# A change to a kernel

A Trainium2 kernel in raw Bass. Each change is traced through the code before it is run; then its result is given, and at the end why.

## The inputs

From the reference program:

~~~python
kernel_name = 'mk_seq_preln_d1_jaxref_r4_531247'
_drawn_inputs = setup_inputs
def setup_inputs(seed: int=0):
    np.random.seed(seed)
    _w = jnp.asarray
    def _L0_attn_setup():
        import jax, jax.numpy as jnp
        import numpy as np
        D_MODEL = 256
        NHEAD = 16
        HEAD_DIM = D_MODEL // NHEAD
        key = jax.random.key(seed)
        ks = jax.random.split(key, 5)
        s = 1.0 / np.sqrt(D_MODEL)
        x = jax.random.normal(ks[0], (4, 512, D_MODEL), dtype=jnp.float32)
        W_qkv = jax.random.uniform(ks[1], (D_MODEL, 3 * D_MODEL), jnp.float32, -s, s)
        b_qkv = jax.random.uniform(ks[2], (3 * D_MODEL,), jnp.float32, -s, s)
        W_out = jax.random.uniform(ks[3], (D_MODEL, D_MODEL), jnp.float32, -s, s)
        b_out = jax.random.uniform(ks[4], (D_MODEL,), jnp.float32, -s, s)
        return {'x': x, 'W_qkv': W_qkv, 'b_qkv': b_qkv, 'W_out': W_out, 'b_out': b_out}
    _L0_attn_in = _L0_attn_setup()
    def _L0_ffn_setup():
        import jax, jax.numpy as jnp
        import numpy as np
        B, L, D, H, E, TOP_K = (4, 512, 256, 1024, 8, 2)
        LN_EPS = 1e-05
        key = jax.random.key(seed)
        ks = jax.random.split(key, 8)
        x = jax.random.normal(ks[0], (B, L, D), dtype=jnp.float32)
        gate_w = jax.random.normal(ks[1], (D, E), dtype=jnp.float32) / np.sqrt(D)
        w1 = jax.random.normal(ks[2], (E, D, H), dtype=jnp.float32) / np.sqrt(D)
        b1 = jnp.zeros((E, H), dtype=jnp.float32)
        w2 = jax.random.normal(ks[3], (E, H, D), dtype=jnp.float32) / np.sqrt(H)
        b2 = jnp.zeros((E, D), dtype=jnp.float32)
        gamma = jnp.ones((D,), dtype=jnp.float32)
        beta = jnp.zeros((D,), dtype=jnp.float32)
        return {'x': x, 'gate_w': gate_w, 'w1': w1, 'b1': b1, 'w2': w2, 'b2': b2, 'gamma': gamma, 'beta': beta}
    _L0_ffn_in = _L0_ffn_setup()
    _d = {'L0_attn_x': _L0_attn_in['x'], 'L0_attn_W_qkv': _L0_attn_in['W_qkv'], 'L0_attn_b_qkv': _L0_attn_in['b_qkv'], 'L0_attn_W_out': _L0_attn_in['W_out'], 'L0_attn_b_out': _L0_attn_in['b_out'], 'L0_ffn_gate_w': _L0_ffn_in['gate_w'], 'L0_ffn_w1': _L0_ffn_in['w1'], 'L0_ffn_b1': _L0_ffn_in['b1'], 'L0_ffn_w2': _L0_ffn_in['w2'], 'L0_ffn_b2': _L0_ffn_in['b2'], 'L0_ffn_gamma': _L0_ffn_in['gamma'], 'L0_ffn_beta': _L0_ffn_in['beta']}
    _x0 = _d['L0_attn_x']
    _d['L0_attn_x'] = jax.random.normal(jax.random.fold_in(jax.random.key(seed), 1), (8, 512, 256), dtype=_x0.dtype)
    del _x0
    return _d
def setup_inputs(seed=0):
    import zlib
    import numpy as np
    out = dict(_drawn_inputs(seed))
    spreads = {'L0_ffn_b1': (0.0, 0.314),
     'L0_ffn_b2': (0.0, 0.1),
     'L0_ffn_gamma': (1.0, 0.2),
     'L0_ffn_beta': (0.0, 0.1)}
    factors = {}
    for name, (base, spread) in spreads.items():
        noise = np.random.default_rng([zlib.crc32(name.encode()), seed]).standard_normal(out[name].shape)
        drawn = base * np.exp(spread * noise) if base else spread * noise
        out[name] = jnp.asarray(drawn.astype(out[name].dtype))
    for name, factor in factors.items():
        out[name] = (out[name] * factor).astype(out[name].dtype)
    return out
~~~

## The kernel

This version passes the check below. Parts that the changes do not touch are left out, as marked.

~~~python
import math
from contextlib import ExitStack
import concourse.bass as bass
import concourse.mybir as mybir
ALU = mybir.AluOpType
ACT = mybir.ActivationFunctionType
AX = mybir.AxisListType
F32 = mybir.dt.float32
F16 = mybir.dt.float16
BF16 = mybir.dt.bfloat16
I32 = mybir.dt.int32
P = 128
# ... lines 13 to 16 left out
        self.base, self.at, self.end = base, start, end
    def take(self, words, dt=F32, **dims):
        a, self.at = self.at, self.at + words
        assert self.at <= self.end, (self.at, self.end)
        v = self.base[:, a:a + words]
        if dt != F32:
            v = v.bitcast(dt)
        if dims:
            names = list(dims)
            v = v.rearrange(f"p ({' '.join(names)}) -> p {' '.join(names)}", **{k: dims[k] for k in names[1:]})
        return v
# ... lines 28 to 30 left out
    def wait_ge(self, sem, value):
        if value > self.past.get(sem, 0):
            self.past[sem] = value
            self.engine.wait_ge(sem, value)
class Steps:
    def __init__(self, sem):
        self.sem, self.count = sem, 0
# ... lines 38 to 41 left out
def build(nc, t):
    B, T, D = t["L0_attn_x"].shape
    E, _, F = t["L0_ffn_w1"].shape
    HD = 16
    H = D // HD
    SCALE = HD ** -0.5
    KC = D // P
    FC = F // P
    TT = T // P
    NT = B * TT
    N = B * T
    HG = 4
    NG = H // HG
# ... lines 55 to 62 left out
    ROW = D + E
    PAIR, HALF_ROWS = 2, P // 2
    HQ = HG // PAIR
    STACK, TOPS = 3 * HD, 2
    BITS, SHIFT = 11, 13
    EW = 2 * KC * F
    HALF = EW // 4
    LATE = 2
    MIDDLE = range(2, E - LATE)
    EARLY = B
    PARTS = []
    for batches in (B // 2, B * 3 // 4, B - 1, B):
        full = -((E * (TILE - 1) - batches * T * TOPK) // TILE) if batches < B else TILES
        first_tile = sum(n for _, n, _ in PARTS)
        PARTS.append((batches, full - first_tile, first_tile))
    PART_OF = [i for i, (_, n, _) in enumerate(PARTS) for _ in range(n)]
    LAST_PART = len(PARTS) - 1
    ctx = ExitStack()
    with ctx:
        sems = {}
        def sem(name):
            if name not in sems:
                sems[name] = ctx.enter_context(nc.semaphore(name))
            return sems[name]
# ... lines 87 to 93 stand in the diff
        acc_dram = t["out"]
        slots_dram = dram("slot_tokens", (E * N, 1), I32)
        late_dram = dram("late_weights", (6, P, 2, HALF), F16)
        weights = ctx.enter_context(nc.sbuf_tensor("weights", [P, E * EW], F32))
        WORDS = 20440
        arena = ctx.enter_context(nc.sbuf_tensor("arena", [P, WORDS], F32))
        banks = ctx.enter_context(nc.psum_tensor("banks", [P, 8, 512], F32))
        keep = Area(arena, 0, 3040)
        ident = keep.take(P)
        ident_h = keep.take(P // 2, F16)
# ... lines 104 to 107 left out
        gamma = keep.take(D)
        beta = keep.take(D)
        b_out = keep.take(D)
        w_out = keep.take(KC * D, k=KC, n=D)
        gate_w = keep.take(KC * E, k=KC, e=E)
        iota_16 = keep.take(P // 2, F16)
# ... lines 114 to 118 left out
        tops = keep.take(2 * E, m=2, e=E)
# ... lines 120 to 123 left out
        so_far = [keep.take(E) for _ in PARTS]
        slot_token = [keep.take(n * TC + LOCAL, I32) for _, n, _ in PARTS]
        b1_now = [keep.take(FC) for _ in range(2)]
        share = keep.take(TC * E, c=TC, e=E)
        weight = [keep.take(TC) for _ in range(2)]
        weight_u = [keep.take(TC) for _ in range(2)]
        HEAD = keep.at
# ... lines 131 to 136 left out
        a2 = Area(arena, HEAD, WORDS)
        lent = Area(weights, (E - LATE) * EW, E * EW)
        stacks = [[a2.take(HQ * T // 2, F16, h=HQ, t=T) for _ in range(2)] for _ in range(4)]
        q_st, k_st = [pair[0] for pair in stacks], [pair[1] for pair in stacks]
# ... lines 141 to 148 stand in the diff
        o_inverse = [a2.take(T) for _ in range(KC)]
        sums = [a2.take(HG * TT) for _ in range(2)]
        turned = a2.take(KC * T, k=KC, t=T)
        x2 = a2.take(TT * D, t=TT, d=D)
        rows = a2.take(TT * D, t=TT, d=D)
        W_AT = a2.at
        w_parts = a2.take(EW // 4, F16, s=2, w=F)
        w_high, w_low = w_parts[:, 0, :], w_parts[:, 1, :]
        w_raw = [a2.take(HALF), w_parts.rearrange("p s w -> p (s w)").bitcast(F32)]
        W_END = a2.at
        top = [a2.take(HG * TT, j=PAIR, h=HQ, t=TT) for _ in range(2)]
        top_small = a2.take(HG * TT, j=PAIR, h=HQ, t=TT)
        top_part = a2.take(TOPS * HG * TT // 2, F16, s=TOPS, j=PAIR, h=HQ, t=TT)
        top_T = a2.take(P // 2, F16)
        moments = a2.take(TT * 6, t=TT, s=6)
        mean_var = a2.take(TT * 2, t=TT, s=2)
        newton = [a2.take(2 * TT, n=2, t=TT) for _ in range(3)]
        shift = a2.take(2 * TT, n=2, t=TT)
        one_more = a2.take(TT)
        logit = a2.take(TT * E, t=TT, e=E)
        g1, g2 = a2.take(TT * E, t=TT, e=E), a2.take(TT * E, t=TT, e=E)
        first, second, gap, one, share_1 = (a2.take(TT) for _ in range(5))
        choice = a2.take(TT * TOPK * E, t=TT, k=TOPK, e=E)
        orders = a2.take(TT * TOPK, t=TT, k=TOPK)
        chosen = a2.take(TT * E // 2, BF16, t=TT, e=E)
        before = a2.take(TT * E, t=TT, e=E)
        by_choice = a2.take(TT * TOPK * E, t=TT, k=TOPK, e=E)
        rank, chunk, row_base, slot_at = (a2.take(TT * TOPK, dt, t=TT, k=TOPK) for dt in (F32, I32, F32, F32))
        slot_index = [a2.take(TT * TOPK, I32, t=TT, k=TOPK) for _ in range(2)]
        counts = a2.take((TT + 1) * E)
        shares = a2.take(TT * E, t=TT, e=E)
        a1 = Area(weights, MIDDLE.start * EW, MIDDLE.stop * EW)
        x_in = [a1.take(TT * D, t=TT, d=D) for _ in range(4)]
        x_norm = [a1.take(TT * D, t=TT, d=D) for _ in range(2)]
        x_T = [a1.take(KC * T, k=KC, t=T) for _ in range(2)]
        w_qkv = a1.take(KC * 3 * D, k=KC, n=3 * D)
# ... lines 185 to 192 stand in the diff
        a3 = Area(arena, W_AT, W_END)
        y = [a3.take(TC * D, c=TC, d=D) for _ in range(2)]
        left, tiles_int, first_chunk, source_chunk = (a3.take(E, dt) for dt in (F32, I32, I32, I32))
        tiles_e, ends, starts, ones_e, newly = (a3.take(E) for _ in range(5))
        ended = a3.take(max(n for _, n, _ in PARTS) * E, j=max(n for _, n, _ in PARTS), e=E)
        table = a3.take(2 * E * LOCAL, I32, e=E, c=2 * LOCAL)
        a4 = Area(arena, HEAD, STACKS_END)
        gathered = [a4.take(TC * ROW, c=TC, d=ROW) for _ in range(3)]
        assert a4.at <= HEAD + 2 * 2 * (HQ * T // 2)
        xt_high = [a4.take(KC * TILE // 2, F16, k=KC, s=TILE) for _ in range(2)]
        xt_low = [a4.take(KC * TILE // 2, F16, k=KC, s=TILE) for _ in range(2)]
        h_32 = [a4.take(2 * TILE, c=2, s=TILE) for _ in range(2)]
        a5 = Area(arena, STACKS_END, STACKS_END + HG * PT_LEN)
        h_high = a5.take(FC * TILE // 2, F16, c=FC, s=TILE)
        h_low = a5.take(FC * TILE // 2, F16, c=FC, s=TILE)
        b2_all = a5.take(E * D)
        weighed_b2 = [a5.take(TC * D, c=TC, d=D) for _ in range(2)]
        w_sb = weights[:, :].rearrange("p (e w) -> p e w", e=E)
        w_16 = weights[:, :].bitcast(F16).rearrange("p (e m k s w) -> p e m k s w", e=E, m=2, k=2, s=2)
        matrices = [(e_, m_) for e_ in [*range(E - LATE, E), *range(E - LATE)] for m_ in range(2)]
        pieces = [(e_, m_, k_) for e_ in range(E) for m_ in range(2) for k_ in range(2)]
        late_pieces = pieces[4 * (E - LATE):4 * (E - LATE) + LENT]
# ... lines 215 to 357 left out
        TURNS, O_BANK = (4, 5, 6), 7
# ... lines 359 to 376 left out
        for number, use in enumerate(uses):
            before_use[number] = last_in.get(bank_of[number])
            last_in[bank_of[number]] = number
            if before_use[number] is not None:
                assert place_of[uses[before_use[number]][1]] < place_of[use[0]], use
            elif bank_of[number] == O_BANK:
# ... lines 383 to 385 left out
        for number, use in enumerate(uses):
            first_use.setdefault(use[0], number)
        def turn_bank(number):
            return banks[:, bank_of[number], :]
        def turn_free(number):
            return sem(uses[before_use[number]][2]), uses[before_use[number]][3]
        def attention_left(bank):
            if bank in last_turn:
                return sem(uses[last_turn[bank]][2]), uses[last_turn[bank]][3]
            if bank == O_BANK:
                return sem("o_copied"), UNITS
            return sem("maxed"), M_SLOTS * UNITS
        def side_bank(stage, n):
            return turn_bank(side[(stage, n)][0])
        def side_out(stage, n):
            number = side[(stage, n)][0]
# ... lines 402 to 407 stand in the diff
            return M_SLOTS * u + slot
        def max_banks(u, slot):
            first_bank = 2 * (max_use(u, slot) % 2)
            return banks[:, first_bank:first_bank + 2, :]
        def over_tiles(vec):
            return vec.unsqueeze(1).broadcast_to([P, TT, vec.shape[1]])
        def column(c, n):
            return c.unsqueeze(2).broadcast_to([P, TT, n])
# ... lines 416 to 421 left out
        def tensor(pe):
            w = Once(pe)
            def turn(b):
                w.wait_ge(sem("consts"), 1)
                w.wait_ge(sem("normed"), b + 1)
                for k in range(KC):
                    if b > 0:
                        w.wait_ge(sem("v_added"), 2 * (b - 1) + k + 1)
                    for tt in range(TT):
                        m = pe.transpose(banks[:, (4, 7)[k], tt * P:(tt + 1) * P],
                                         x_norm[b % 2][:, tt, k * P:(k + 1) * P], ident)
                    m.then_inc(sem("x_turned"), 1)
            def project(b):
# ... lines 435 to 444 left out
                for c in range(2 * KC):
                    number = 2 * KC * b + c
                    bank = banks[:, 5 + c % 2, :]
                    if number >= 2:
                        w.wait_ge(sem("qk_full"), number - 1)
# ... lines 450 to 460 left out
            def take_side(stage, n):
                number = side[(stage, n)][0]
                if before_use[number] is not None:
                    w.wait_ge(*turn_free(number))
                elif bank_of[number] == O_BANK:
                    w.wait_ge(*attention_left(O_BANK))
# ... lines 467 to 472 left out
            def maxima_scores(u, slot, j):
                half = slice(HALF_ROWS * j, HALF_ROWS * j + STACK)
# ... lines 475 to 497 left out
            def scores_T(u, i, number):
                j, blocks = E_USES[i]
                half = slice(HALF_ROWS * j, HALF_ROWS * j + STACK + TOPS)
                if before_use[number] is not None:
                    w.wait_ge(*turn_free(number))
# ... lines 503 to 506 left out
            def combo(u, i):
                if i == 0:
                    w.wait_ge(sem("top_in"), 16 * PAIR * TOPS * (u + 1))
                number = first_use[("combo", (u, i))]
                later, slot = divmod(M_SLOTS * u + i + AHEAD, M_SLOTS)
                scores_T(u, 2 * i, number)
# ... lines 513 to 516 left out
                scores_T(u, 2 * i + 1, number + 1)
                if later < UNITS:
                    maxima_masks(later, slot)
            def turn_tops(bank):
                return pe.transpose(bank.bitcast(F16)[0:TOPS * HG * TT, 0:P],
                                    top_part.rearrange("p s j h t -> p (s j h t)"), ident_h)
            def first_top_turn():
                w.wait_ge(sem("top_split"), 1)
                w.wait_ge(sem("v_added"), 2 * B)
                turn_tops(banks[:, O_BANK, :]).then_inc(sem("first_top"), 1)
            def top_turn(u):
                w.wait_ge(sem("top_split"), u + 1)
                bank = take_side("top_turn", u)
                turn_tops(bank).then_inc(sem("side_made"), 1)
# ... lines 531 to 536 stand in the diff
                    else:
# ... lines 538 to 544 stand in the diff
            def out_proj(b, half):
                w.wait_ge(sem("o_divided"), KC * (b + 1))
                w.wait_ge(sem("vectors_in"), 96)
                bank = take_side("out_proj", (b, half))
                for s in range(2):
                    tt = 2 * half + s
                    for k in range(KC):
                        m = pe.matmul(bank[:, s * D:(s + 1) * D], o_inverse[k][:, tt * P:(tt + 1) * P], w_out[:, k, :],
# ... lines 553 to 591 left out
            def hidden(j, c2):
# ... lines 593 to 599 left out
                w.wait_ge(sem("late_in"), 16 * LENT)
# ... lines 601 to 635 left out
            w.wait_ge(sem("qk_full"), 2 * KC * B)
            w.wait_ge(sem("v_added"), 2 * B)
# ... lines 638 to 660 left out
        def scalar(act):
# ... lines 662 to 672 left out
            def normalise(b):
# ... lines 674 to 678 left out
                for tt in range(TT):
                    m = act.activation(x_norm[b % 2][:, tt, :], x_in[b % 4][:, tt, :], ACT.Identity,
                                       bias=newton_1[i % 2][3][:, col + tt:col + tt + 1],
                                       scale=newton_1[i % 2][1][:, col + tt:col + tt + 1])
                m.then_inc(sem("normed"), 1)
            def turn(b):
                if b >= 2:
                    w.wait_ge(sem("qk_made"), 2 * KC * (b - 1))
                for k in range(KC):
                    w.wait_ge(sem("x_turned"), 2 * b + k + 1)
                    act.copy(x_T[b % 2][:, k, :], banks[:, (4, 7)[k], :]).then_inc(sem("xT"), 1)
            def project(b):
                if 0 < b < B - 1:
                    normalise(b + 1)
                w.wait_ge(sem("qk_scales"), 1)
                for c in range(2 * KC):
# ... lines 695 to 703 stand in the diff
                    act.activation(qk_full[number % 2], banks[:, 5 + c % 2, :], ACT.Identity, bias=b_qk[:, c:c + 1],
                                   scale=scale).then_inc(sem("qk_full"), 1)
                    if b == 0 and c == 0:
                        normalise(1)
                    if c == 1 and b + 1 < B:
                        turn(b + 1)
                    if (b, c) == (B - 1, 2):
                        w.wait_ge(sem("first_top"), 1)
                        copy_tops(banks[:, O_BANK, :]).then_inc(sem("first_top_copied"), 1)
            def copy_tops(bank):
                return act.copy(top_T[0:TOPS * HG * TT, :], bank.bitcast(F16)[0:TOPS * HG * TT, 0:P])
            def exponentials(u, i):
                for s in range(2):
                    if u >= 2:
                        w.wait_ge(sem("weighed"), TT * (u - 1))
                    else:
                        w.wait_ge(sem("tops"), 2 * LATE)
# ... lines 721 to 723 left out
                    h, kt, _ = blocks[0]
                    if kt == 2:
                        act.activation(p_T[u % 2][:, j:HG:PAIR, 2 * T:PT_LEN], bank.rearrange("p (h c) -> p h c", h=2),
# ... lines 727 to 734 left out
            def copy_o(u):
# ... lines 736 to 738 left out
                act.copy(o_raw, banks[:, O_BANK, :]).then_inc(sem("o_copied"), 1)
# ... lines 740 to 762 left out
            def copy_out(b, half):
                w.wait_ge(sem("side_made"), side_made("out_proj", (b, half)))
                if b > 0:
                    w.wait_ge(sem("side_made"), side_made("gate", b - 1))
                act.copy(turned[:, half, :], side_bank("out_proj", (b, half))).then_inc(sem("act_freed"), 1)
# ... lines 768 to 785 left out
            def load_late(i, e_, m_, k_):
                w.wait_ge(sem("weighed"), TT * (UNITS - 1))
                w.wait_ge(sem("w_stored"), 32 * LENT)
# ... lines 789 to 797 left out
            def gelu(j, c2):
# ... lines 799 to 803 left out
                for c in range(2):
                    m = act.activation(h_32[r % 2][:, c, :], banks[:, 1 + c2, c * TILE:(c + 1) * TILE], ACT.Gelu,
                                       bias=b1_now[j % 2][:, 2 * c2 + c:2 * c2 + c + 1], scale=UNDO_1)
# ... lines 807 to 827 left out
            for stage, n in timetable:
# ... lines 829 to 845 left out
                    scale_sum(*n)
                elif stage == "gap_exp":
                    gap_exp(n)
                elif stage == "load_weights":
                    w.wait_ge(sem("qk_made"), 2 * KC * B)
# ... lines 851 to 857 stand in the diff
                    high_weights(n)
                elif stage == "load_late":
                    load_late(n, *splits[n])
                elif stage == "turn_high":
                    turn_high(n)
# ... lines 863 to 866 left out
        def vector(v):
            w = Once(v)
            own = Steps(sem("vector_steps"))
            def both(out, a, b, op):
                return v.scalar_tensor_tensor(out, a, 1.0, b, ALU.mult, op)
# ... lines 872 to 876 left out
            def rsqrt_step(step, s, y_, u_):
                if step == 0:
                    return v.tensor_scalar(y_.bitcast(I32), s.bitcast(I32), 1, None, ALU.logical_shift_right)
                if step == 1:
                    return v.tensor_scalar(y_.bitcast(I32), y_.bitcast(I32), -1.0, float(0x5F3759DF), ALU.mult, ALU.add)
# ... lines 882 to 919 left out
            def qk_scales_2():
                w.wait_ge(sem("qk_all"), 1)
                exponent, up = Q_TMP[:, 0:2].bitcast(I32), Q_TMP[:, 2:4].bitcast(I32)
                m = own.mark(v.scalar_tensor_tensor(Q_OWN[:, 0:2], Q_ALL[:, 0:2], float(D), Q_ALL[:, 2:4], ALU.mult,
                                                    ALU.add))
# ... lines 925 to 929 left out
                own.mark(v.tensor_scalar(up, exponent, -1.0, float(2 * 127 + BITS), ALU.mult, ALU.add))
                m = own.mark(v.tensor_scalar(exponent, exponent, float(-BITS), None, ALU.add))
# ... lines 932 to 936 left out
                for i in range(2):
                    m = v.tensor_scalar(b_qk[:, KC * i:KC * (i + 1)], b_qk[:, KC * i:KC * (i + 1)], Q_SCALE[:, i:i + 1],
                                        None, ALU.mult)
                m.then_inc(sem("qk_scales"), 1)
            def project(b, following):
                for half in range(2):
# ... lines 943 to 952 stand in the diff
                        next(following, None)
                    if b >= OPEN:
# ... lines 955 to 961 stand in the diff
                w.wait_ge(sem(f"w_in{m_}{e_}"), 16)
                v.tensor_reduce(tops[:, m_, e_:e_ + 1], w_sb[:, e_, m_ * EW // 2:(m_ + 1) * EW // 2], AX.X, ALU.max,
                                apply_absolute_value=True).then_inc(sem("tops"), 1)
            def find_scales():
                w.wait_ge(sem("vectors_in"), 96)
                w.wait_ge(sem("tops"), 2 * E)
                v.tensor_reduce(S_TMP[:, 0:2], tops, AX.X, ALU.max)
# ... lines 969 to 971 left out
            def find_scales_2():
                w.wait_ge(sem("all_tops"), 1)
                root = math.ceil(math.sqrt(D))
                m = own.mark(v.scalar_tensor_tensor(S_TOP[:, 2:3], S_TOP[:, 2:3], float(root), S_TOP[:, 3:4],
                                                    ALU.mult, ALU.add))
                w.wait_ge(own.sem, m)
                m = own.mark(v.scalar_tensor_tensor(S_TOP[:, 3:4], S_TOP[:, 2:3], float(D), S_TOP[:, 0:1],
                                                    ALU.mult, ALU.mult))
                w.wait_ge(own.sem, m)
                m = own.mark(both(S_TOP[:, 3:4], S_TOP[:, 3:4], S_TOP[:, 4:5], ALU.add))
# ... lines 982 to 1017 left out
            def add_out(b, half):
                w.wait_ge(sem("with_bias"), b + 1)
                w.wait_ge(*side_out("out_proj", (b, half)))
                own_x = x2[:, 2 * half:2 * half + 2, :]
                v.tensor_tensor(own_x, turned[:, half, :].rearrange("p (s d) -> p s d", s=2), own_x,
                                ALU.add).then_inc(sem("out_added"), 1)
# ... lines 1024 to 1042 left out
            def shifts(b):
# ... lines 1044 to 1046 left out
                v.tensor_scalar(one_more, newton[1][:, 0, :], 1.0, None, ALU.add).then_inc(sem("shifts"), 1)
            def gamma_last(b):
# ... lines 1049 to 1051 left out
                v.tensor_tensor(rows, rows, over_tiles(beta), ALU.add).then_inc(sem("beta_added"), 1)
            choose_at = [0]
            def choose(b, step):
                k, part = divmod(step, 6)
# ... lines 1056 to 1073 left out
            def gate_gap(b):
                w.wait_ge(own.sem, choose_at[0])
                both(gap, second, first, ALU.subtract).then_inc(sem("gap"), 1)
            def gate_weights(b, step):
# ... lines 1078 to 1080 left out
                else:
# ... lines 1082 to 1090 left out
                    elif step == 5:
                        if b > 0:
                            w.wait_ge(sem("shares_out"), 16 * b)
                        both(shares, g1, g2, ALU.add).then_inc(sem("shares"), 1)
# ... lines 1095 to 1098 left out
            def mark_chosen(b):
# ... lines 1100 to 1102 left out
                both(chosen, choice[:, :, 0, :], choice[:, :, 1, :], ALU.add).then_inc(sem("chosen"), 1)
            def rank_of(b, step):
                if step > 0:
                    w.wait_ge(own.sem, route_at[0])
                if step == 0:
# ... lines 1108 to 1116 left out
                    both(running, running, counts[:, TT * E:(TT + 1) * E], ALU.add).then_inc(sem("counted"), 1)
# ... lines 1118 to 1133 left out
                else:
                    if b >= 2:
                        w.wait_ge(sem(f"placed{b % 2}"), 16 * TT * TOPK * (b // 2))
                    v.scalar_tensor_tensor(slot_index[b % 2], chunk, float(1 - P * LOCAL), slot_at, ALU.mult,
                                           ALU.add).then_inc(sem("slots_known"), 1)
                    return
                route_at[0] = own.mark(i)
            def low_weights(i):
# ... lines 1142 to 1145 left out
                v.scalar_tensor_tensor(low, w_raw[raw_buffer[i]], SCALE_W[splits[i][1]], high, ALU.mult,
                                       ALU.subtract).then_inc(sem("w_low"), 1)
            laid_at = [0]
            def lay_out(i, step):
# ... lines 1150 to 1153 left out
                if step == 0:
                    w.wait_ge(own.sem, so_far_at[i])
                    w.wait_ge(sem("w_low"), W_SPLITS)
                    if i == 0:
                        own.mark(v.memset(ones_e, 1.0))
                        v.tensor_copy(table, spare_row[:, 0:1].unsqueeze(2).broadcast_to([P, E, 2 * LOCAL])).then_inc(
# ... lines 1160 to 1210 left out
            def stage_bias(j):
# ... lines 1212 to 1214 left out
                which = v.value_load(tile_of[0:1, j:j + 1], min_val=0, max_val=E - 1)
                v.tensor_copy(b1_now[j % 2], b1_sb.rearrange("p e c -> p (e c)")[:, bass.ds(which * FC, FC)]).then_inc(
                    sem("staged"), 1)
            def turn_low(j):
                s, g = j % 2, gathered[j % 3]
                w.wait_ge(sem("xt_high"), j + 1)
                v.scalar_tensor_tensor(xt_low[s], banks[:, 0, :].rearrange("p (k s) -> p k s", k=KC), SCALE_X, xt_high[s],
                                       ALU.mult, ALU.subtract).then_inc(sem("xt_low"), 1)
# ... lines 1223 to 1231 left out
                v.tensor_reduce(weight[s], share, AX.X, ALU.add).then_inc(sem("weight"), 1)
                w.wait_ge(sem("weight"), j + 1)
                v.tensor_scalar(weight_u[s], weight[s], UNDO_2, None, ALU.mult).then_inc(sem("weight_u"), 1)
            def split_hidden(j, c2):
# ... lines 1236 to 1243 left out
                v.scalar_tensor_tensor(h_low[:, 2 * c2:2 * c2 + 2, :], h_32[r % 2], SCALE_H,
                                       h_high[:, 2 * c2:2 * c2 + 2, :], ALU.mult, ALU.subtract).then_inc(sem("h_low"), 1)
# ... lines 1246 to 1324 left out
        def gpsimd(g):
# ... lines 1326 to 1339 left out
            g.affine_select(out=upper_b, in_=upper_b, compare_op=ALU.is_gt, fill=0.0, base=0, pattern=[[1, P]],
                            channel_multiplier=-1)
            g.iota(b_out[:, 0:P].bitcast(I32), [[1, P]], base=0, channel_multiplier=0)
            g.iota(b_out[:, P:P + E].bitcast(I32), [[-1, E]], base=E, channel_multiplier=0)
            g.iota(spare_row, [[0, LOCAL]], base=N, channel_multiplier=1)
# ... lines 1345 to 1353 stand in the diff
                    w.wait_ge(sem("side_made"), side_made("top_turn", u - 1))
                elif u == 1:
                    w.wait_ge(sem("first_top"), 1)
                m = own.mark(g.tensor_scalar(top_small, top[u % 2], 2.0 ** -SHIFT, None, ALU.mult))
                w.wait_ge(own.sem, m)
                m = own.mark(g.tensor_copy(top_part[:, 0], top_small))
                w.wait_ge(own.sem, m)
                g.tensor_tensor(top_part[:, 1], top_small, top_part[:, 0], ALU.subtract).then_inc(sem("top_split"), 1)
            def divide(b, k):
                for half in range(2):
                    w.wait_ge(sem(f"inverse_moved{half}"), 16 * (KC * b + k + 1))
                    w.wait_ge(sem(f"o_moved{half}"), 32 * (KC * b + k + 1))
                g.tensor_tensor(o_inverse[k], o_dense[k], o_inverse[k], ALU.mult).then_inc(sem("o_divided"), 1)
            def place(b, tt):
                w.wait_ge(sem("slots_known"), b + 1)
                w.wait_ge(sem("spare_slots"), 16)
                for i, (batches, _, _) in enumerate(PARTS):
# ... lines 1371 to 1376 left out
            def mask(u, part):
                p = p_T[u % 2]
                if part < 2:
                    w.wait_ge(sem("exped"), exp_use(u, 4 * part + 4))
# ... lines 1381 to 1407 left out
            def scatter(j):
                w.wait_ge(sem("y_made"), j + 1)
                w.wait_ge(sem("acc_out"), 16 * PARTS[PART_OF[j]][0])
                for c in range(TC):
                    if TC * j + c > 0:
                        w.wait_ge(sem("added"), 16 * (TC * j + c))
                    g.indirect_dma_start(
                        acc_dram[:, :], bass.IndirectOffsetOnAxis(slot_of(j, c), 0),
                        y[j % 2][:, c, :], None, compute_op=ALU.add).then_inc(sem("added"), 16)
            top_split(0)
            for stage, n in timetable:
# ... lines 1419 to 1430 left out
                elif stage == "with_bias":
                    w.wait_ge(sem("x_again"), 16 * (n + 1))
                    w.wait_ge(sem("vectors_in"), 96)
                    g.tensor_tensor(x2, x2, over_tiles(b_out), ALU.add).then_inc(sem("with_bias"), 1)
# ... lines 1435 to 1437 left out
                elif stage == "beta" and n < B - 2:
                    w.wait_ge(own.sem, m)
                    g.tensor_tensor(rows, rows, over_tiles(beta), ALU.add).then_inc(
# ... lines 1441 to 1445 left out
        def sync(sp):
            w = Once(sp)
            sp.dma_start(w_qkv, t["L0_attn_W_qkv"].rearrange("(k p) n -> p k n", p=P)).then_inc(sem("w_qkv_in"), 16)
            bias = t["L0_attn_b_qkv"]
            sp.dma_start(b_qk, bias[0:2 * D].rearrange("(c p) -> p c", p=P), allow_slow_non_contiguous=True).then_inc(
                sem("w_qkv_in"), 16)
            sp.dma_start(b_v, rows_of(bias[2 * D:3 * D])).then_inc(sem("w_qkv_in"), 16)
            w.wait_ge(sem("numbers"), 1)
            sp.dma_start(gamma, rows_of(t["L0_ffn_gamma"])).then_inc(sem("vectors_in"), 16)
            sp.dma_start(beta, rows_of(t["L0_ffn_beta"])).then_inc(sem("vectors_in"), 16)
            sp.dma_start(b_out, rows_of(t["L0_attn_b_out"])).then_inc(sem("vectors_in"), 16)
            sp.dma_start(w_out, t["L0_attn_W_out"].rearrange("(k p) n -> p k n", p=P)).then_inc(sem("vectors_in"), 16)
            sp.dma_start(gate_w, t["L0_ffn_gate_w"].rearrange("(k p) e -> p k e", p=P)).then_inc(sem("vectors_in"), 16)
            sp.dma_start(b1_sb, t["L0_ffn_b1"].rearrange("e (c p) -> p e c", p=P),
                         allow_slow_non_contiguous=True).then_inc(sem("vectors_in"), 16)
            sp.dma_start(slots_dram.rearrange("(e p c) o -> p e (c o)", e=E, p=P),
                         spare_row.unsqueeze(1).broadcast_to([P, E, LOCAL])).then_inc(sem("spare_slots"), 16)
            w.wait_ge(sem("rows_zero"), 1)
            sp.dma_start(rows_dram[N:N + P, 0:D], rows[:, 0, :]).then_inc(sem("spare_rows"), 16)
            sp.dma_start(rows_dram[N:N + P, D:ROW], rows[:, 1, 0:E]).then_inc(sem("spare_rows"), 16)
            for b in range(PARTS[0][0], B):
                sp.dma_start(rows_dram[b * T:(b + 1) * T, 0:D].rearrange("(t p) d -> p t d", p=P), rows).then_inc(
                    sem("spare_rows"), 16)
                sp.dma_start(rows_dram[b * T:(b + 1) * T, D:ROW].rearrange("(t p) e -> p t e", p=P),
                             rows[:, :, 0:E]).then_inc(sem("spare_rows"), 16)
            w.wait_ge(sem("spare_rows"), 32 * (B - PARTS[0][0] + 1))
            sp.dma_start(acc_dram[N:N + P, :], rows[:, 0, :]).then_inc(sem("spare_acc"), 16)
            def load_unit(u):
                b, g = divmod(u, NG)
                s = u % 4
# ... lines 1476 to 1483 stand in the diff
                        sp.dma_start(stack[here, :, :],
                                     qk_dram[which, b, g * HG + j:(g + 1) * HG:PAIR].rearrange("h s d t -> (s d) h t")
                                     ).then_inc(sem(f"qk_in{s}"), 16)
            def load_v(u):
                b, g = divmod(u, NG)
                if u >= 2:
# ... lines 1490 to 1498 stand in the diff
                    w.wait_ge(sem(f"o_moved{u % 2}"), 32 * (u // 2))
                sp.dma_start(o_dram[u % 2], o_raw).then_inc(sem("o_kept"), 16)
            def move_o(u):
                b, g = divmod(u, NG)
                k, half = divmod(g, 2)
# ... lines 1504 to 1508 left out
                heads = o_dram[u % 2].rearrange("(h s) t -> h s t", h=HG)
                sp.dma_start(o_dense[k][HG * HD * half:HG * HD * (half + 1), :], heads[:, 0:HD, :]).then_inc(
                    sem(f"o_moved{u % 2}"), 16)
                sp.dma_start(sums[u % 2], heads[:, HD, :].rearrange("h (a c) -> h a c", c=HG * TT)).then_inc(
                    sem(f"o_moved{u % 2}"), 16)
            def keep_inverse(u):
# ... lines 1515 to 1517 left out
                sp.dma_start(inverse_dram[u % 2].rearrange("h (a c) -> (h a) c", c=HG * TT), sums[u % 2]).then_inc(
                    sem(f"inverse_kept{u % 2}"), 16)
            def move_inverse(u):
                b, g = divmod(u, NG)
                k, half = divmod(g, 2)
# ... lines 1523 to 1525 left out
                sp.dma_start(o_inverse[k][HG * HD * half:HG * HD * (half + 1), :],
                             inverse_dram[u % 2].unsqueeze(1).broadcast_to([HG, HD, T])).then_inc(
                    sem(f"inverse_moved{u % 2}"), 16)
            def load_raw(i, e_, m_, k_):
                if raw_before[i] is not None:
                    w.wait_ge(sem("w_low"), raw_before[i] + 1)
                elif i > 0:
                    w.wait_ge(sem("w_stored"), 32 * LENT)
# ... lines 1534 to 1538 left out
            def store_weights(i):
                w.wait_ge(sem("w_low"), i + 1)
                for s_, part in enumerate(parts_of(i)):
                    sp.dma_start(late_dram[i, :, s_, :], part).then_inc(sem("w_stored"), 16)
            def load_again(b):
                if b > 0:
                    w.wait_ge(sem("acc_out"), 16 * b)
                sp.dma_start(x2, t["L0_attn_x"][b].rearrange("(t p) d -> p t d", p=P)).then_inc(sem("x_again"), 16)
            def load_table(i):
                batches = PARTS[i][0]
                for half in range(2):
                    w.wait_ge(sem(f"placed{half}"), 16 * TT * TOPK * ((batches + 1 - half) // 2))
# ... lines 1551 to 1553 left out
                sp.dma_start(table[:, :, 0:LOCAL], slots_dram.rearrange("(e p c) o -> p e (c o)", e=E, p=P)).then_inc(
                    sem("table_in"), 16)
            def top_in(u):
# ... lines 1557 to 1561 left out
                for s in range(TOPS):
                    for j in range(PAIR):
                        row, first_row = HALF_ROWS * j + STACK + s, (PAIR * s + j) * HQ * TT
                        sp.dma_start(q_st[u % 4][row:row + 1, :, :].rearrange("o h (t c) -> o (h t) c", c=P),
                                     top_T[first_row:first_row + HQ * TT, :]).then_inc(sem("top_in"), 16)
            for b in range(B):
                for c in range(2 * KC):
                    if c == 0:
# ... lines 1570 to 1581 stand in the diff
                    load_unit(b - 2)
                if b == 5:
                    load_v(0)
            for stage, n in timetable:
                if stage == "load_v":
# ... lines 1587 to 1605 left out
                elif stage == "b2":
                    w.wait_ge(sem("weighed"), TT * UNITS)
                    sp.dma_start(b2_all, rows_of(t["L0_ffn_b2"].rearrange("e d -> (e d)"))).then_inc(sem("b2_in"), 16)
# ... lines 1609 to 1618 left out
                elif stage == "acc_out":
                    w.wait_ge(sem("summed"), n + 1)
                    sp.dma_start(acc_dram[n * T:(n + 1) * T, :].rearrange("(t p) d -> p t d", p=P), x2).then_inc(
                        sem("acc_out"), 16)
            w.wait_ge(sem("added"), 16 * SC)
        block = ctx.enter_context(nc.Block())
# ... lines 1625 to 1645 left out
    got = run_bass_kernel_spmd(nc, [arrays], core_ids=[0])
    return got.results[0]["out"][:tokens].reshape(shape)
~~~

## The check

Each version is built for the chip and then run in the instruction-level simulator with its race detector on. The run must end, and the outputs must be finite and agree with the reference within bounds. A version can fail by a data race, a semaphore race, a deadlock, NaN or inf, wrong values, a read of memory that it has not written, or a refusal by the build. The simulator fills memory that was never written with NaN and refuses most reads of bytes that still belong to an earlier tile. The race detector takes semaphore waits and drains, with what follows from them, as order. Queue order serves between TensorE's matmuls and transposes, except in the row-tile case below; on another engine it does not order a compute instruction's write after an earlier compute instruction's read, whatever the distance. It also counts as data races, when nothing orders them, two engines on one PSUM bank and 32-partition quadrant, reads included; two matmuls from different row tiles of one tiling mode into one bank and quadrant; and two Pool instructions in which different Q7 cores both read or both write the same 16 partitions, the cores being counted from each operand's start partition. A wait on an engine's compute instruction covers its earlier compute instructions. Most reads of SBUF or PSUM bytes last written under another tensor's name are refused, padding included.

## Change 1, to the kernel above

~~~diff
--- before.py
+++ after.py
@@ -87,7 +87,7 @@
         def dram(name, shape, dt):
             return nc.dram_tensor(name, shape, dt).ap()
         qk_dram = dram("qk_parts", (2, B, H, 3, HD, T), F16)
-        v_dram = dram("v_rows", (B, T, H, 2 * HD), F32)
+        v_dram = dram("v_rows", (B, T, H, HD), F32)
         o_dram = dram("weighed_values", (2, P, T), F32)
         inverse_dram = dram("inverse_sums", (2, HG, T), F32)
         rows_dram = dram("token_rows", (N + P, ROW), F32)
@@ -141,8 +141,11 @@
         STACKS_END = a2.at
         PT_AT, PT_LEN = (0, 640, 1024, 512), TT * (TT + 1) // 2 * P
         p_T = [area.take(HG * PT_LEN, h=HG, c=PT_LEN) for area in (lent, a2)]
-        v_one = [area.take(TT * HG * 2 * HD, t=TT, h=HG, d=2 * HD) for area in (lent, a2)]
-        LENT = -(-(HG * PT_LEN + TT * HG * 2 * HD) // HALF)
+        V_WIDE = (HG + 1) * HD
+        V_LEN = TT * V_WIDE + (HG - 1) * HD
+        v_one = [area.take(V_LEN) for area in (lent, a2)]
+        v_blocks = [x[:, 0:TT * V_WIDE].rearrange("p (t d) -> p t d", t=TT) for x in v_one]
+        LENT = -(-(HG * PT_LEN + V_LEN) // HALF)
         assert LENT == late_dram.shape[0] and LENT * HALF == 3 * EW // 2
         o_raw = a2.take(T)
         o_dense = [a2.take(T) for _ in range(KC)]
@@ -185,8 +188,8 @@
         b_qk = a1.take(2 * KC)
         b_v = a1.take(D)
         qk_full = [a1.take(T) for _ in range(2)]
-        qk_part = [a1.take(2 * T // 2, F16, s=2, t=T) for _ in range(2 * KC)]
-        v_out = a1.take(2 * TT * D, t=TT, h=H, d=2 * HD)
+        qk_part = [[a1.take(2 * T // 2, F16, s=2, t=T) for _ in range(2 * KC)] for _ in range(2)]
+        v_out = a1.take(TT * D, t=TT, d=D)
         moments_1 = [a1.take(2 * TT * 6, t=2 * TT, s=6) for _ in range(2)]
         mean_var_1 = [a1.take(2 * TT * 2, t=2 * TT, s=2) for _ in range(2)]
         newton_1 = [[a1.take(2 * TT) for _ in range(4)] for _ in range(2)]
@@ -402,6 +405,11 @@
             return sem(uses[number][2]), uses[number][3]
         def side_made(stage, n):
             return side[(stage, n)][1]
+        def qk_stored(c, b):
+            return sem(f"qk_store{c}_{b % 2}"), 48 * (b // 2 + 1)
+        def v_and_ones(u, kt, h):
+            a, gap_ = kt * V_WIDE + h * HD, (HG - h) * HD
+            return v_one[u % 2][:, a:a + 2 * gap_].rearrange("p (s c) -> p s c", s=2)[:, :, 0:HD]
         def exp_use(u, i):
             return BANKS_A_UNIT * u + i
         def max_use(u, slot):
@@ -531,6 +539,7 @@
             def weigh(u, kt):
                 w.wait_ge(sem("masked"), 3 * u + (3 if kt == 2 else 2))
                 if kt == W_ORDER[0]:
+                    w.wait_ge(sem("ones_set"), 1)
                     w.wait_ge(sem(f"v_in{u % 2}"), 16 * (u // 2 + 1))
                     if u > 0:
                         w.wait_ge(sem("o_copied"), u)
@@ -538,7 +547,7 @@
                         w.wait_ge(sem("first_top_copied"), 1)
                 for h in range(HG):
                     a, width = PT_AT[kt], T - kt * P
-                    m = pe.matmul(banks[32 * h:32 * h + 32, O_BANK, kt * P:T], v_one[u % 2][:, kt, h, :],
+                    m = pe.matmul(banks[32 * h:32 * h + 32, O_BANK, kt * P:T], v_and_ones(u, kt, h),
                                   p_T[u % 2][:, h, a:a + width], start=(kt == W_ORDER[0]), stop=(kt == W_ORDER[-1]),
                                   tile_position=(0, 32 * h))
                 m.then_inc(sem("weighed"), 1)
@@ -695,9 +704,9 @@
                     number = 2 * KC * b + c
                     scale = Q_SCALE[:, c // KC:c // KC + 1]
                     w.wait_ge(sem("qk_made"), number + 1)
-                    if b > 0:
-                        w.wait_ge(sem(f"qk_store{c}"), 48 * b)
-                    act.activation(qk_part[c][:, 0, :], banks[:, 5 + c % 2, :], ACT.Identity, bias=b_qk[:, c:c + 1],
+                    if b >= 2:
+                        w.wait_ge(*qk_stored(c, b - 2))
+                    act.activation(qk_part[b % 2][c][:, 0, :], banks[:, 5 + c % 2, :], ACT.Identity, bias=b_qk[:, c:c + 1],
                                    scale=scale)
                     if number >= 2:
                         w.wait_ge(sem("qk_low"), number - 1)
@@ -851,7 +860,8 @@
                     w.wait_ge(sem("v_added"), 2 * B)
                     w.wait_ge(sem("qk_low"), 2 * KC * B)
                     for c in range(2 * KC):
-                        w.wait_ge(sem(f"qk_store{c}"), 48 * B)
+                        w.wait_ge(*qk_stored(c, B - 2))
+                        w.wait_ge(*qk_stored(c, B - 1))
                     w.wait_ge(sem("v_store"), 16 * B)
                     load_weights(*matrices[n])
                 elif stage == "high_weights":
@@ -943,10 +953,9 @@
                     w.wait_ge(sem("v_made"), 2 * b + half + 1)
                     if b > 0:
                         w.wait_ge(sem("v_store"), 16 * b)
-                    v.tensor_tensor(v_out[:, 2 * half:2 * half + 2, :, 0:HD],
-                                    banks[:, (4, 7)[half], :].rearrange("p (s h d) -> p s h d", s=2, h=H),
-                                    b_v.rearrange("p (h d) -> p h d", h=H).unsqueeze(1).broadcast_to([P, 2, H, HD]),
-                                    ALU.add).then_inc(sem("v_added"), 1)
+                    v.tensor_tensor(v_out[:, 2 * half:2 * half + 2, :],
+                                    banks[:, (4, 7)[half], :].rearrange("p (s d) -> p s d", s=2),
+                                    b_v.unsqueeze(1).broadcast_to([P, 2, D]), ALU.add).then_inc(sem("v_added"), 1)
                 for c in range(2 * KC):
                     number = 2 * KC * b + c
                     for _ in range(8):
@@ -955,7 +964,7 @@
                         for slot in opening[c]:
                             maxima(b - OPEN, slot)
                     w.wait_ge(sem("qk_full"), number + 1)
-                    both(qk_part[c][:, 1, :], qk_full[number % 2], qk_part[c][:, 0, :], ALU.subtract).then_inc(
+                    both(qk_part[b % 2][c][:, 1, :], qk_full[number % 2], qk_part[b % 2][c][:, 0, :], ALU.subtract).then_inc(
                         sem("qk_low"), 1)
             def magnitude(i):
                 e_, m_ = matrices[i]
@@ -1345,9 +1354,12 @@
             g.iota(token_of, [[P, NT]], base=0, channel_multiplier=1).then_inc(sem("consts"), 1)
             w.wait_ge(sem("qk_own"), 1)
             g.partition_all_reduce(Q_ALL, Q_OWN, P, bass.bass_isa.ReduceOp.max).then_inc(sem("qk_all"), 1)
+            g.memset(v_blocks[1][:, :, HG * HD:V_WIDE], 1.0)
             for s in range(4):
-                g.memset(k_st[s], float(2 ** SHIFT))
-            g.memset(v_out[:, :, :, HD:2 * HD], 1.0).then_inc(sem("memory_set"), 1)
+                m = g.memset(k_st[s], float(2 ** SHIFT))
+            m.then_inc(sem("memory_set"), 1)
+            w.wait_ge(sem("tops"), 2 * LATE)
+            g.memset(v_blocks[0][:, :, HG * HD:V_WIDE], 1.0).then_inc(sem("ones_set"), 1)
             def top_split(u):
                 w.wait_ge(sem("maxed"), M_SLOTS * (u + 1))
                 if u > 1:
@@ -1476,8 +1488,8 @@
                 if u >= 4:
                     w.wait_ge(sem("scored_T"), BANKS_A_UNIT * (u - 3))
                 w.wait_ge(sem("memory_set"), 1)
-                w.wait_ge(sem(f"qk_store{g // 2}"), 48 * (b + 1))
-                w.wait_ge(sem(f"qk_store{KC + g // 2}"), 48 * (b + 1))
+                w.wait_ge(*qk_stored(g // 2, b))
+                w.wait_ge(*qk_stored(KC + g // 2, b))
                 for j in range(PAIR):
                     here = slice(HALF_ROWS * j, HALF_ROWS * j + STACK)
                     for stack, which in ((q_st[s], 0), (k_st[s], 1)):
@@ -1490,9 +1502,9 @@
                     w.wait_ge(sem("weighed"), TT * (u - 1))
                 w.wait_ge(sem("v_store"), 16 * (b + 1))
                 w.wait_ge(sem("tops"), 2 * LATE)
-                sp.dma_start(v_one[u % 2].rearrange("p t h d -> p t (h d)"),
+                sp.dma_start(v_blocks[u % 2][:, :, 0:HG * HD],
                              v_dram[b].rearrange("(t p) h d -> p t (h d)", p=P)[
-                                 :, :, g * HG * 2 * HD:(g + 1) * HG * 2 * HD]).then_inc(sem(f"v_in{u % 2}"), 16)
+                                 :, :, g * HG * HD:(g + 1) * HG * HD]).then_inc(sem(f"v_in{u % 2}"), 16)
             def keep_o(u):
                 w.wait_ge(sem("o_copied"), u + 1)
                 if u >= 2:
@@ -1570,12 +1582,12 @@
                         w.wait_ge(sem("v_added"), 2 * b + 2)
                         w.wait_ge(sem("memory_set"), 1)
                         sp.dma_start(v_dram[b].rearrange("(t p) h d -> p t (h d)", p=P),
-                                     v_out.rearrange("p t h d -> p t (h d)")).then_inc(sem("v_store"), 16)
+                                     v_out).then_inc(sem("v_store"), 16)
                     w.wait_ge(sem("qk_low"), 2 * KC * b + c + 1)
                     which, head = c // KC, (c % KC) * (P // HD)
                     for block, part in enumerate(((0, 1, 0), (0, 0, 1))[which]):
-                        sp.dma_start(qk_dram[which, b, head:head + P // HD, block, :, :], qk_part[c][:, part, :]).then_inc(
-                            sem(f"qk_store{c}"), 16)
+                        sp.dma_start(qk_dram[which, b, head:head + P // HD, block, :, :], qk_part[b % 2][c][:, part, :]).then_inc(
+                            qk_stored(c, b)[0], 16)
                     if (b, c) == (B - 1, 2):
                         top_in(0)
                 if 2 <= b < 5:
~~~

### Trace

1. Diff in order.
- `v_dram` narrows to (B, T, H, HD).
- `v_one` becomes 368 flat words with the view `v_blocks`. `LENT` is recomputed.
- `qk_part` gets two parities. `v_out` loses its ones columns.
- `qk_stored` and `v_and_ones` are new.
- `weigh` gains a wait on `ones_set` and a new stationary operand.
- The scalar `project` waits only from b >= 2. `load_weights` waits on both parities.
- The vector V add and `both(...)` are re-indexed.
- Pool memsets: two into `v_blocks`, none into `v_out`. `memory_set` moves, and there is a new wait on `tops`.
- `load_unit`, `load_v`, the V store and the qk stores follow.

2. Sizes in the lent area. H=16, HG=4, TT=4, so V_WIDE=80 and V_LEN=320+48=368. p_T takes 4*1280=5120 words, and with v_one 5488 of 8192. LENT=ceil(5488/1024)=6, and 6*1024=6144=3*4096/2, so both asserts hold. In a2 everything after `v_one` moves down 144 words, so the arena gets emptier. a5 still ends at the end of `p_T[1]`, before `v_one[1]`.

3. Space in a1, limit 4*4096=16384 words. x_in 4096, x_norm 2048, x_T 2048, w_qkv 1536, b_qk 4, b_v 256, qk_full 1024, qk_part 8*512=4096, v_out 1024, moments_1 96, mean_var_1 32, newton_1 64. Sum: 16324. It fits by 60 words (240 bytes), and the `take` assert is satisfied.

4. Does the new operand address the right words? For kt=0, h=0: a=0, gap 64, slice 0:128, two rows starting at 0 and 64, 16 words each: V of head 0, then the ones. For kt=1, h=2: a=112, gap 32, starts 112 and 144=80+64. For kt=3, h=3: a=288, gap 16, starts 288 and 304. For kt=3, h=0: slice 240:368 ends exactly at V_LEN, but only 240:256 and 304:320 are read. The tail 320:368 is cut away by `[:, :, 0:HD]`. The stationary operand has 2*16=32 columns for 32 output partitions at column tile 32h. Partitions still come from dim 0, and the later dims are element steps inside a partition, as the Trainium skill's SBUF page requires. Output rows remain 16 values and 16 sums, so `heads[:, HD, :]` still finds the sum.

5. Who writes the ones before the read? `v_blocks[1]` is set by Pool ahead of `memory_set`; `v_blocks[0]` by the memset with `ones_set`. The tensor engine waits for `ones_set` >= 1 before the first weigh, and that wait covers the earlier Pool memset too. Each bank keeps its ones for 16 units. `load_v` writes only columns 0:64 of each 80-word row, so columns 64:80 survive. `load_late` overwrites the lent part only after weighed >= 4*31=124, when unit 30, the last even one, is finished. These disjoint interleaved fp32 words in SBUF are not a race. The names are `arena` and `weights`, the same as in the reads.

6. Can the memset of `v_blocks[0]` destroy expert 6 or 7 data still being read? Words 5120.. of the lent area lie in expert 7. The first four `matrices` are (6,0), (6,1), (7,0), (7,1). Pool waits `tops` >= 4; each `tops` increment comes from the reduce that follows a wait on `w_in`. Both the DMA write and the vector read are therefore ordered ahead. `load_v` relies on the same count.

7. Does that Pool wait close a cycle? Pool stands before `top_split(0)` until `tops` reaches 4. Sync already waits for that count inside `load_v(0)` at b=5, before its stores of b=6. In the version before, scalar `project(7)` needed 48*7 from those stores, so the vector engine must issue the four reduces before anything that needs `project(7)`. The vector order is not changed there. `top_split` is first needed by the tensor engine at (7, 1), in `first_top_turn`, and the Pool results needed earlier, `consts`, `qk_all` and `memory_set`, are issued before the wait. No cycle is formed.

8. Store counts. For c=0: b=0 brings sem `qk_store0_0` to 48, b=1 brings `_1` to 48, b=2 brings `_0` to 96, b=6 to 192, b=7 brings `_1` to 192. `qk_stored(c, b)` gives 48, 48, 96, 192, 192. Can b=2 increments meet the wait for 48? They are issued after `qk_low` of b=2, which follows `qk_full`, which follows the scalar's wait for 48. So the sem is at 48 before the next DMA on it starts, which is the separation the Trainium skill's DMA page wants for shared semaphores.

9. Buffer reuse. Scalar b=2 writes `qk_part[0][c][:, 0]` after all three b=0 stores. The vector writes part 1 only after `qk_full` number+1, behind that same wait. At b=1 the buffer is fresh, so the dropped wait guards nothing. `qk_full[number % 2]` keeps its wait on `qk_low`, and the PSUM bank keeps the tensor engine's wait on `qk_full`. At the end `load_weights` waits for 192 on every c and both parities, plus `qk_low`, `v_added` and `v_store` 128, before the middle experts overwrite a1. EARLY=8 matrices cover experts 6, 7, 0, 1 only, outside a1.

10. V path. The add has three operands of shape [128, 2, 256]: one PSUM input, one broadcast SBUF input. It still waits `v_store` 16*b. The store moves [128, 4, 256] both ways. The load takes g*64:(g+1)*64 of 256 into [128, 4, 64]. `load_v` waits `v_store` 16*(b+1) and, for u >= 2, weighed TT*(u-1). Shapes and guards match.

11. `memory_set` now rides on the last `k_st` memset, which completes after the earlier Pool ones. `load_unit` still waits on it. `v_out` no longer has any Pool writer, so nothing else needs it.

12. Weighing. The riskiest new access is the two-block stationary read, closed by the addresses in step 4 and by `w.wait_ge(sem("ones_set"), 1)`. What stays open is whether the builder takes a two-free-dimension stationary fp32 operand; no printed line or rule forbids it. No data race, count error or cycle was found. The forecast is a pass.

Verdict before the run: it passes the check (chance of passing: 85 in 100).

### Result

The version was refused by the build.

~~~text
AssertionError: matmul: the stationary operand (lhsT) lowers to [[32768, 128], [64, 2], [1, 16]], which must be a [K, M] pattern with exactly one free dimension (got 3 dims including the partition dim); slice or rearrange lhsT so its free dims merge (the compiler back end: "RHS AP can only have one free dimension")
  line 1657, in kernel: build(nc, tensors)
  line 1637, in build: block.tensor(tensor)
  line 655, in tensor: weigh(*n)
  line 550, in weigh: m = pe.matmul(banks[32 * h:32 * h + 32, O_BANK, kt * P:T], v_and_ones(u, kt, h),
~~~

## Trying a fix

Trace step 12 left this open. `v_and_ones(u, kt, h)` lowers to partition pair [32768, 128] and free pairs [64, 2], [1, 16]; for h = 0 the gap of `(HG - h) * HD` is 64, so V and ones cannot merge. A repair must put each head's 32 columns side by side, as `v_one` did before, filling V from narrow `v_dram`.

~~~diff
--- before.py
+++ after.py
@@ -142,9 +142,6 @@
         PT_AT, PT_LEN = (0, 640, 1024, 512), TT * (TT + 1) // 2 * P
         p_T = [area.take(HG * PT_LEN, h=HG, c=PT_LEN) for area in (lent, a2)]
-        V_WIDE = (HG + 1) * HD
-        V_LEN = TT * V_WIDE + (HG - 1) * HD
-        v_one = [area.take(V_LEN) for area in (lent, a2)]
-        v_blocks = [x[:, 0:TT * V_WIDE].rearrange("p (t d) -> p t d", t=TT) for x in v_one]
-        LENT = -(-(HG * PT_LEN + V_LEN) // HALF)
+        v_one = [area.take(TT * HG * 2 * HD, t=TT, h=HG, d=2 * HD) for area in (lent, a2)]
+        LENT = -(-(HG * PT_LEN + TT * HG * 2 * HD) // HALF)
         assert LENT == late_dram.shape[0] and LENT * HALF == 3 * EW // 2
         o_raw = a2.take(T)
@@ -408,7 +405,4 @@
         def qk_stored(c, b):
             return sem(f"qk_store{c}_{b % 2}"), 48 * (b // 2 + 1)
-        def v_and_ones(u, kt, h):
-            a, gap_ = kt * V_WIDE + h * HD, (HG - h) * HD
-            return v_one[u % 2][:, a:a + 2 * gap_].rearrange("p (s c) -> p s c", s=2)[:, :, 0:HD]
         def exp_use(u, i):
             return BANKS_A_UNIT * u + i
@@ -541,5 +535,5 @@
                 if kt == W_ORDER[0]:
                     w.wait_ge(sem("ones_set"), 1)
-                    w.wait_ge(sem(f"v_in{u % 2}"), 16 * (u // 2 + 1))
+                    w.wait_ge(sem(f"v_in{u % 2}"), 16 * TT * (u // 2 + 1))
                     if u > 0:
                         w.wait_ge(sem("o_copied"), u)
@@ -548,5 +542,5 @@
                 for h in range(HG):
                     a, width = PT_AT[kt], T - kt * P
-                    m = pe.matmul(banks[32 * h:32 * h + 32, O_BANK, kt * P:T], v_and_ones(u, kt, h),
+                    m = pe.matmul(banks[32 * h:32 * h + 32, O_BANK, kt * P:T], v_one[u % 2][:, kt, h, :],
                                   p_T[u % 2][:, h, a:a + width], start=(kt == W_ORDER[0]), stop=(kt == W_ORDER[-1]),
                                   tile_position=(0, 32 * h))
@@ -1355,10 +1349,10 @@
             w.wait_ge(sem("qk_own"), 1)
             g.partition_all_reduce(Q_ALL, Q_OWN, P, bass.bass_isa.ReduceOp.max).then_inc(sem("qk_all"), 1)
-            g.memset(v_blocks[1][:, :, HG * HD:V_WIDE], 1.0)
+            g.memset(v_one[1][:, :, :, HD:2 * HD], 1.0)
             for s in range(4):
                 m = g.memset(k_st[s], float(2 ** SHIFT))
             m.then_inc(sem("memory_set"), 1)
             w.wait_ge(sem("tops"), 2 * LATE)
-            g.memset(v_blocks[0][:, :, HG * HD:V_WIDE], 1.0).then_inc(sem("ones_set"), 1)
+            g.memset(v_one[0][:, :, :, HD:2 * HD], 1.0).then_inc(sem("ones_set"), 1)
             def top_split(u):
                 w.wait_ge(sem("maxed"), M_SLOTS * (u + 1))
@@ -1503,7 +1497,8 @@
                 w.wait_ge(sem("v_store"), 16 * (b + 1))
                 w.wait_ge(sem("tops"), 2 * LATE)
-                sp.dma_start(v_blocks[u % 2][:, :, 0:HG * HD],
-                             v_dram[b].rearrange("(t p) h d -> p t (h d)", p=P)[
-                                 :, :, g * HG * HD:(g + 1) * HG * HD]).then_inc(sem(f"v_in{u % 2}"), 16)
+                for tt in range(TT):
+                    sp.dma_start(v_one[u % 2][:, tt, :, 0:HD],
+                                 v_dram[b, tt * P:(tt + 1) * P, g * HG:(g + 1) * HG, :]).then_inc(
+                        sem(f"v_in{u % 2}"), 16)
             def keep_o(u):
                 w.wait_ge(sem("o_copied"), u + 1)
~~~

`v_one[u % 2][:, kt, h, :]` has one free dimension of 32 contiguous words. Each V bank returns to 512 words, so `LENT` stays 6 and the arena returns to its earlier fit. Loading V takes four DMAs per unit, and the wait counts 64 for each use; the next load on a bank still follows `weighed`. The ones persist, because the loads touch only columns 0:16 of each head. Remaining risks are a left-out user of `v_in`, or a second fault in the new `qk_part` parities. Chance of passing: 86 in 100.

The patched version passed the check.

The pass confirms that a stationary operand with one free dimension is accepted, and that the four loads with a wait of 64 per use fit; the patched version was not run on a chip. The patch cures the fault for the check. It gives up the shared ones and the single V load per unit. "A repair must put each head's 32 columns side by side" is too strong: the message asks for one free dimension, which a constant step also gives.

## Why change 1 failed

The deciding rule is the builder's, and it quotes the compiler back end for it: whatever its addresses, a stationary operand outside DoubleRow must lower to one partition dimension and one free dimension.

Before the change, `v_one[u % 2][:, kt, h, :]` kept it for every head, because a head's values and its ones lay side by side in `v_one`; `v_out` carried the ones and the load copied both. Only h=3 of the new operand, where `gap_` equals `HD`, would still merge.

On a chip. The build refuses this version, so no program exists and nothing reaches a chip.

The trace in hindsight. Step 4 worked out the pattern correctly ("starting at 0 and 64, 16 words each") and then checked its addresses and its 32 columns. The Trainium skill's SBUF page, which it cites, says where later dims lead inside a partition, not how many free dimensions a stationary operand may have.

Step 12 asked the right question and passed over it because nothing printed forbade the form. The printed code gave the form no precedent: the one other printed matmul, in `out_proj`, takes `o_inverse[k][:, tt * P:(tt + 1) * P]`, with one free dimension, and the remaining matmuls are left out. An untested form on the riskiest line called for a lower chance than 85.

The space total of step 3 and the store counts of step 8 hold on recount, and the patched version, which keeps both, passed.

To carry over. When a layout change makes a matmul's stationary operand gather separate runs, write out its [step, count] pairs after merging, for each index. Outside DoubleRow, more than one free dimension is refused by this builder, even where every address is right.
